# A change to a kernel

A Trainium2 kernel in raw Bass. Each change is traced through the code before it is run; then its result is given, and at the end why.

## The inputs

The reference program's inputs, by name, type and shape:

~~~text
L0_attn_x: float32 [4, 512, 256]
L0_attn_Wq: float32 [256, 256]
L0_attn_Wk: float32 [256, 16]
L0_attn_Wv: float32 [256, 16]
L0_attn_Wo: float32 [256, 256]
L0_ffn_gate_w: float32 [8, 256]
L0_ffn_gate_bias: float32 [8]
L0_ffn_shared_gw: float32 [704, 256]
L0_ffn_shared_dw: float32 [256, 352]
L0_ffn_up_w: float32 [8, 352, 256]
L0_ffn_down_w: float32 [8, 256, 176]
L1_attn_in_proj_w: float32 [1280, 256]
L1_attn_dt_in_proj_w: float32 [128, 256]
L1_attn_dt_proj_w: float32 [512, 128]
L1_attn_dt_proj_b: float32 [512]
L1_attn_conv_w: float32 [512, 4]
L1_attn_conv_b: float32 [512]
L1_attn_A_log: float32 [512, 16]
L1_attn_D: float32 [512]
L1_attn_out_proj_w: float32 [256, 512]
L1_ffn_gate_w: float32 [64, 256]
L1_ffn_gu_w: float32 [64, 128, 256]
L1_ffn_dp_w: float32 [64, 256, 64]
L1_ffn_sh_gate_w: float32 [64, 256]
L1_ffn_sh_up_w: float32 [64, 256]
L1_ffn_sh_down_w: float32 [256, 64]
L1_ffn_sh_gate1_w: float32 [1, 256]
~~~

## The kernel

This version passes the check below. Parts that the changes do not touch are left out, as marked.

~~~python
from contextlib import ExitStack
import concourse.bass as bass
from concourse import mybir
P = 128
ALU = mybir.AluOpType
ACT = mybir.ActivationFunctionType
AX = mybir.AxisListType
F32 = mybir.dt.float32
F32R = mybir.dt.float32r
BF16 = mybir.dt.bfloat16
U32 = mybir.dt.uint32
NEG = -1.0e30
TAKEN = -3.0e38
RING = 2
WSLOTS = 4
# ... lines 16 to 19 left out
    cut = next((e * expert_rows for e in range(1, experts + 1) if lo < e * expert_rows < hi), lo + 64)
    return [(0, cut - lo, min(lo // expert_rows, experts)), (cut - lo, P, min(cut // expert_rows, experts))]
def macaron_kernel(nc, a, out):
    NBATCH, SEQ, C = a["L0_attn_x"].shape
    KT = C // P
# ... lines 25 to 27 left out
    HEADS = C // a["L0_attn_Wk"].shape[1]
    HD = a["L0_attn_Wk"].shape[1]
    SCALE = float(HD) ** -0.5
# ... lines 31 to 42 left out
    DI, NST = a["L1_attn_A_log"].shape
    DXB = 128
    XH = DXB // NST
    REP = DI // DXB
    JT = DI // P
    OZ, OX, OB, OC = 0, DI, 2 * DI, 2 * DI + DXB
    WIN = OC + DI
    TAPS = a["L1_attn_conv_w"].shape[1]
    REC = 2 * KT * P + C
    assert (SEQ, C, KT, NT, HD, NST, JT, REP, H1, TOP0) == (512, 256, 2, 4, 16, 16, 4, 4, 64, 2)
    with ExitStack() as ctx:
# ... lines 54 to 66 left out
        iwh = sb("iwh", [P, RING, SEQ], F32R)
        iwl = sb("iwl", [P, RING, SEQ], F32R)
        bqh = sb("bqh", [2 * NST, JT, SEQ], F32R)
        bql = sb("bql", [2 * NST, JT, SEQ], F32R)
        sel_b = sb("sel_b", [2 * NST, NST, P], F32R)
        sel_c = sb("sel_c", [P, NST, P], F32R)
        w_in = sb("w_in", [P, KT, WIN])
        w_dtin = sb("w_dtin", [P, KT, P])
        w_dt = sb("w_dt", [P, DI])
        w_out = sb("w_out", [P, JT, C])
        wq = sb("wq", [P, KT, C])
        wk = sb("wk", [P, KT, HPT, HD])
        wv = sb("wv", [P, KT, HD])
        wo = sb("wo", [P, KT, C])
# ... lines 81 to 91 left out
        conv_w = sb("conv_w", [P, JT, TAPS])
        conv_b = sb("conv_b", [P, JT])
        dt_b = sb("dt_b", [P, JT])
        d_skip = sb("d_skip", [P, JT])
        a_neg = sb("a_neg", [P, JT, NST])
# ... lines 97 to 110 left out
        XPAD = SEQ + TAPS - 1
        ARENA = RING * XPAD + (NBATCH * KT + 6 * RING + DECAYS + 3) * SEQ
        arena = sb("arena", [P, ARENA])
        wts = [sq[:, c, 1, :] for c in range(RING)]
        def region(at, *dims):
# ... lines 116 to 119 left out
            v = arena[:, at:at + n]
# ... lines 121 to 123 left out
            return v, at + n
        stage, o = region(0, WSLOTS, 3, C)
        st_in, o = region(o, 10, C)
        st_dtin, o = region(o, C)
        st_dt, o = region(o, JT, P)
        st_out, o = region(o, KT, DI)
        st_g0, o = region(o, C)
        st_g1, o = region(o, C)
        outbuf = region(0, 16, C)[0]
# ... lines 133 to 138 left out
        osb, o = region(o, NT, C)
        oT, o = region(o, KT, SEQ)
        est0, o = region(o, RING, 3, C)
        att_end = o
        est1 = sq[:, :, :, :].rearrange("p r k s -> p (r k s)")[:, 0:RING * 3 * C].rearrange("p (u w c) -> p u w c", u=RING, w=3)
# ... lines 144 to 148 left out
        zg, o = region(0, RING, SEQ)
        xpad, o = region(o, RING, XPAD)
        xact, o = region(o, RING, SEQ)
# ... lines 152 to 160 left out
        xns, o = region(o, NBATCH, KT, SEQ)
        assert o == ARENA
        convd = sq[:, :, :, :].rearrange("p r k s -> p (r k s)").rearrange("p (g n) -> p g n", n=P)
        dtx = xpad[:, :, TAPS - 1:XPAD]
        bh_all = xnh[:, :, :, :].rearrange("p r k s -> p (r k) s")
        bl_all = xnl[:, :, :, :].rearrange("p r k s -> p (r k) s")
        dt_in = xn[:, :, :, :].rearrange("p r k s -> p (r k) s")
        ps = ctx.enter_context(nc.psum_tensor("ps", [P, 8, SEQ], F32))
# ... lines 169 to 215 left out
        x_updated = sem("x_updated")
# ... lines 217 to 236 left out
        dt_in_kept = sem("dt_in_kept")
        bq_in = [sem(f"bq_in{j}") for j in range(JT)]
        proj_ready = sem("proj_ready")
        proj_taken = sem("proj_taken")
# ... lines 241 to 250 left out
        c_lo = sem("c_lo")
        b_spread = sem("b_spread")
        c_spread = sem("c_spread")
# ... lines 254 to 258 left out
        y_gated = sem("y_gated")
        y_out = sem("y_out")
        stored = sem("stored")
        past_sp, past_pool, past_pe, past_dve = (sem(f"past_{e}") for e in ("sp", "pool", "pe", "dve"))
# ... lines 263 to 267 left out
        F0A, ATT, F0B, F1A, SSM, F1B = range(6)
        ROUTED = {F0A: 0, F0B: 1, F1A: 2, F1B: 3}
        TILES = {F0A: TILES0, F0B: TILES0, F1A: TILES1, F1B: TILES1}
        FFNS = [F0A, F0B, F1A, F1B]
        PAIRS_OF = NBATCH // 2
        NCONST = 25
        D0 = 18
        D1 = 15
        def tiles_before(layer, pr):
            return sum(PAIRS_OF * TILES[f] for f in FFNS if f < layer) + pr * TILES[layer]
        def slot_uses(layer, s):
            return len([t for t in range(TILES[layer]) if t % WSLOTS == s])
        def slot_count(layer, pr, s):
            return sum(PAIRS_OF * slot_uses(f, s) for f in FFNS if f < layer) + pr * slot_uses(layer, s)
        def ring_uses(layer, s):
            return len([t for t in range(TILES[layer]) if t % RING == s])
        def ring_count(layer, pr, s):
            return sum(PAIRS_OF * ring_uses(f, s) for f in FFNS if f < layer) + pr * ring_uses(layer, s)
        def dve_route_before(layer, chunk):
            n = 0
            for f in FFNS:
                if f < layer:
                    n = n + NBATCH * (D0 if f in (F0A, F0B) else D1)
            return n + chunk * (D0 if layer in (F0A, F0B) else D1)
        def ROUTED_EXP(layer, chunk):
            return ROUTED[layer] * NBATCH + chunk
        def x_before(layer):
# ... lines 295 to 304 stand in the diff
        def weight_pieces(g):
            if g == TILES0:
                return [(0, H1, a["L1_ffn_sh_gate_w"], a["L1_ffn_sh_up_w"], a["L1_ffn_sh_down_w"])]
            found, r, end = [], g * P, min(g * P + P, ROWS0)
            up, down = a["L0_ffn_up_w"], a["L0_ffn_down_w"]
            shared, sdown = a["L0_ffn_shared_gw"], a["L0_ffn_shared_dw"]
            while r < end:
                e = min(r // H0, E0)
                i = r - e * H0
                m = min((H0 if e < E0 else HS) - i, end - r)
                if e < E0:
                    w = up[e, i:i + m, :], up[e, H0 + i:H0 + i + m, :], down[e, :, i:i + m]
                else:
                    w = shared[HS + i:HS + i + m, :], shared[i:i + m, :], sdown[:, i:i + m]
                found.append((r - g * P, r - g * P + m, *w))
                r += m
            return found
        def padding(g):
            return {TILES0 - 1: ROWS0 - P * (TILES0 - 1), NPREP - 1: H1}.get(g, P)
        def stage_count(g):
            return 48 * sum(len(weight_pieces(x)) for x in range(g % WSLOTS, g + 1, WSLOTS))
        @block.sync
        def _(sp):
            xr = a["L0_attn_x"].rearrange("b (t p) c -> p (b t) c", p=P)
            sp.dma_start(xnat[:, :].rearrange("p (t c) -> p t c", c=C), xr[:, 0:8, :]).then_inc(x_loaded, 16)
            sp.dma_start(xnat2[:, :].rearrange("p (t c) -> p t c", c=C), xr[:, 8:16, :]).then_inc(x_loaded, 16)
# ... lines 331 to 357 left out
            sp.sem_inc(route_stored, 16 * RING)
            for s in range(WSLOTS):
                sp.sem_inc(e_stored[s], 16)
            def route_out(layer, c, chunk, routed):
                sp.wait_ge(route_kept, routed + 1)
                sp.sem_inc(past_sp, 1)
# ... lines 364 to 366 left out
            def load_record(layer, t, s, g):
                src = wrec0 if layer in (F0A, F0B) else wrec1
                sp.wait_ge(down_done, 2 * (g - WSLOTS + 1) + RING)
                sp.sem_inc(past_sp, 1)
                sp.dma_start(wslot[:, s, :, :].rearrange("p h w -> p (h w)").bitcast(F32), src[bass.ds(t, 1), :, :].rearrange("t p w -> (t p) w")).then_inc(wrec_in[s], 16)
            def load_routing(pr, r, g, pieces):
                sp.wait_ge(weighted, 2 * (g - RING + 1) + RING)
                sp.sem_inc(past_sp, 1)
# ... lines 375 to 377 left out
            def ffn(layer):
                n = TILES[layer]
                with sp.Fori(0, PAIRS_OF) as pr:
                    base = tiles_before(layer, pr)
                    sp.wait_ge(down_done, 2 * base + RING)
                    sp.sem_inc(past_sp, 1)
# ... lines 384 to 389 left out
                    sp.sem_inc(past_sp, 1)
# ... lines 391 to 409 left out
            def expert_records():
                gu, dp = a["L1_ffn_gu_w"], a["L1_ffn_dp_w"]
                sp.wait_ge(xn_ready, KT * NBATCH * (ATT + 1))
                with sp.Fori(0, PAIRS // WSLOTS) as h:
                    for u in range(WSLOTS):
                        E = WSLOTS * h + u
                        sp.wait_ge(e_turned, E + 1)
                        sp.sem_inc(past_sp, 1)
# ... lines 418 to 424 left out
                    for u in range(WSLOTS):
                        E = WSLOTS * h + u
                        sp.wait_ge(e_lo, E + 2)
                        sp.sem_inc(past_sp, 1)
# ... lines 429 to 432 left out
            def ssm():
                def move_b(b, j):
                    rows = slice(2 * NST * j, 2 * NST * (j + 1))
# ... lines 436 to 438 left out
                for j in range(JT):
                    move_b(0, j)
                sp.wait_ge(b_lo, NBATCH)
                with sp.Fori(0, NBATCH - 1) as b:
                    for j in range(JT):
                        sp.wait_ge(bx_done, STEPS * b + NST * (j + 1) + RING)
                        sp.sem_inc(past_sp, 1)
# ... lines 446 to 457 left out
        def turned_groups():
            groups = []
            for b in range(NBATCH):
                half = (xnat if b < 2 else xnat2).rearrange("p (t c) -> p t c", c=C)
# ... lines 462 to 464 left out
            for r in range(0, 10, 2):
                srcs = [(st_in[:, r + q, k * P:k * P + P], (2 * k + q) * P) for k in range(KT) for q in range(2)]
                whole = lambda v: v[:, 0:SEQ].rearrange("p (k n) -> p k n", k=KT)
                if r < JT:
                    copies = [(w_in[:, :, OZ + r * P:OZ + r * P + 2 * P], whole)]
                elif r == JT:
                    xrep = w_in[:, :, OX:OX + DI].rearrange("p k (h r n) -> p k h r n", h=XH, r=REP)
# ... lines 472 to 474 left out
                    copies.append((w_in[:, :, OB:OB + DXB], lambda v: whole(v)[:, :, P:2 * P]))
                else:
                    copies = [(w_in[:, :, OC + (r - 6) * P:OC + (r - 4) * P], whole)]
                groups.append((srcs, P, copies))
            groups.append(([(st_dtin[:, k * P:k * P + P], k * P) for k in range(KT)], P,
                           [(w_dtin[:, :, :], lambda v: v[:, 0:C].rearrange("p (k n) -> p k n", k=KT))]))
            groups.append(([(st_dt[:, j, :], j * P) for j in range(JT)], P, [(w_dt[:, :], lambda v: v[:, 0:DI])]))
            for h in range(2):
                srcs = [(st_out[:, k, (2 * h + j) * P:(2 * h + j + 1) * P], (2 * j + k) * P)
                        for j in range(2) for k in range(KT)]
                groups.append((srcs, P, [(w_out[:, 2 * h:2 * h + 2, :],
# ... lines 486 to 500 left out
        def _(pool):
            done = [0]
            def link(ins):
                done[0] += 1
                ins.then_inc(consts, 1)
                pool.wait_ge(consts, done[0])
            selt = arena[:, 8192:8192 + NST * P]
            selt_b = arena[:, 8192 + NST * P:8192 + 2 * NST * P]
# ... lines 509 to 511 left out
            link(pool.memset(ones[:], 1.0 / C))
# ... lines 513 to 526 left out
            link(pool.affine_select(out=selt.rearrange("p (n h m) -> p n h m", n=NST, h=HPT),
                                    in_=selt.rearrange("p (n h m) -> p n h m", n=NST, h=HPT),
                                    compare_op=ALU.not_equal, fill=1.0, base=0,
                                    pattern=[[1, NST], [NST, HPT], [0, NST]], channel_multiplier=-1))
            link(pool.tensor_copy(sel_c[:, :, :].rearrange("p n m -> p (n m)"), selt))
            link(pool.memset(selt_b, 0.0))
            link(pool.affine_select(out=selt_b.rearrange("p (n h m) -> p n h m", n=NST, h=2),
                                    in_=selt_b.rearrange("p (n h m) -> p n h m", n=NST, h=2),
                                    compare_op=ALU.not_equal, fill=1.0, base=0,
                                    pattern=[[1, NST], [NST, 2], [0, 64]], channel_multiplier=-1))
            link(pool.tensor_copy(sel_b[:, :, :].rearrange("p n m -> p (n m)"), selt_b[0:2 * NST, :]))
            assert done[0] == NCONST
# ... lines 539 to 546 left out
            pool.sem_inc(weighted, RING)
            pool.sem_inc(y_added, RING)
            pool.sem_inc(y_gated, 1)
# ... lines 550 to 566 left out
            def ssm():
                def times_x(N, r):
                    pool.wait_ge(proj_taken, JOBS * N + 3 + RING)
                    pool.wait_ge(dt_done, N + 1)
                    pool.tensor_tensor(dtx[:, r, :], dt[:, r, :], xact[:, r, :], ALU.mult).then_inc(dtx_done, 1)
                times_x(0, 0)
                with pool.Fori(0, NBATCH) as b:
                    for j in range(JT):
                        J, r = JT * b + j, j % RING
                        pool.wait_ge(skip_set, J + 1)
                        for n in range(NST):
                            s = STEPS * b + NST * j + n
                            pool.wait_ge(hc_done, s + 1 + RING)
                            pool.wait_ge(y_added, s + RING)
                            pool.tensor_tensor(xact[:, r, :], xact[:, r, :], hc[:, n % RING, :], ALU.add).then_inc(y_added, 1)
                            if n == POOL_AT["dtx"]:
                                times_x(J + 1, (j + 1) % RING)
                        pool.wait_ge(y_added, NST * J + NST + RING)
                        pool.tensor_tensor(xact[:, r, :], xact[:, r, :], zg[:, r, :], ALU.mult).then_inc(y_gated, 1)
            def attention():
                pool.wait_ge(xn_ready, KT * NBATCH * (ATT + 1))
                pool.tensor_copy(xn[:, 0, :, :], xns[:, 0, :, :]).then_inc(xn_copied, 1)
                with pool.Fori(0, NBATCH - 1) as b:
                    pool.wait_ge(qkv_ready, 4 * b + 4)
                    pool.sem_inc(past_pool, 1)
                    pool.tensor_copy(xn[:, 0, :, :], xns[:, b + 1, :, :]).then_inc(xn_copied, 1)
# ... lines 593 to 599 left out
        def _(pe):
            pe.wait_ge(consts, NCONST)
            for n, (srcs, rows, _) in enumerate(TURNED):
# ... lines 603 to 608 left out
                for src, at in srcs:
                    last = pe.transpose(ps[:, 4 + n % RING, at:at + rows], src, ident[0:rows, 0:rows])
                last.then_inc(m_turned, 1)
            for g in range(NPREP):
                s, bank = g % WSLOTS, 2 * (g % RING)
# ... lines 614 to 617 left out
                for w in range(2):
                    for k in range(KT):
                        pe.transpose(ps[:, bank, (2 * k + w) * P:(2 * k + w + 1) * P], stage[:, s, w, k * P:k * P + P], ident[:])
                for k in range(KT):
                    last = pe.transpose(ps[:, bank + 1, k * P:k * P + P], stage[:, s, 2, k * P:k * P + P], ident[:])
                last.then_inc(rec_turned, 1)
            pe.sem_inc(down_done, RING)
            pe.sem_inc(e_turned, WSLOTS)
            pe.sem_inc(c_spread, RING)
            pe.sem_inc(route_turned, 1)
            pe.sem_inc(prob_turned, RING)
            pe.sem_inc(pv_done, RING)
            def product(bank, pairs, start=True, stop=True):
                for n, (w, v) in enumerate(pairs):
                    last = pe.matmul(bank, w, v, start=start and n == 0, stop=stop and n == len(pairs) - 1)
                return last
            def normalise(layer, b, c, x_count):
                R = layer * NBATCH + b
                pe.wait_ge(x_updated, x_count + 1)
                product(ps[:, 4 + c, :], [(ones[:], xT[:, k, b, :]) for k in range(KT)]).then_inc(mean_ready, 1)
                return R
            def variance(R, c):
                pe.wait_ge(squared, R + 1)
                product(ps[:, 6 + c, :], [(ones[:], sq[:, c, k, :]) for k in range(KT)]).then_inc(var_ready, 1)
            def normalise_all(layer):
                for b in range(0, NBATCH, 2):
                    if b:
                        pe.wait_ge(centred, KT * (layer * NBATCH + b))
                    Rs = [normalise(layer, b + c, c, x_before(layer)) for c in range(2)]
# ... lines 647 to 650 left out
            def route(layer, R, c, routed):
                gw, E = (gw0, E0) if layer in (F0A, F0B) else (gw1, R1)
                pe.wait_ge(xn_ready, KT * (R + 1))
                for i in range(NT):
                    last = product(ps[:, 2 + c, i * E:i * E + E],
                                   [(xn[:, c, k, i * P:i * P + P], gw[:, k, :]) for k in range(KT)])
                last.then_inc(logits_ready, 1)
            def route_turn(layer, c, routed):
                rows = R0 if layer in (F0A, F0B) else R1
                pe.wait_ge(route_ready, routed + 2)
                for i in range(NT):
                    last = pe.transpose(ps[0:rows, c, i * P:i * P + P], wr[:, i, 0:rows], ident[:])
                last.then_inc(route_turned, 1)
            def gate_up(q, c, s):
                pe.wait_ge(silu_done, q + 1)
                for w, bank, free, ready in ((0, 4 + c, silu_done, gate_ready), (1, 6 + c, prod_done, up_ready)):
                    if w:
                        pe.wait_ge(prod_done, q + 1)
                    pairs = []
                    for k in range(KT):
                        at = slice((2 * k + w) * P, (2 * k + w + 1) * P)
                        pairs += [(wslot[:, s, 0, at], xnh[:, c, k, :]), (wslot[:, s, 0, at], xnl[:, c, k, :]),
                                  (wslot[:, s, 1, at], xnh[:, c, k, :])]
                    product(ps[:, bank, :], pairs).then_inc(ready, 1)
            def down(q, c, s, start=False, stop=False):
                pe.wait_ge(hid_lo, q + 1 + RING)
                for k in range(KT):
                    at = slice(2 * KT * P + k * P, 2 * KT * P + k * P + P)
                    for n, (w, v) in enumerate(((wslot[:, s, 0, at], iwh[:, c, :]), (wslot[:, s, 0, at], iwl[:, c, :]),
                                                (wslot[:, s, 1, at], iwh[:, c, :]))):
                        last = pe.matmul(ps[:, 2 * c + k, :], w, v, start=start and n == 0, stop=stop and n == 2,
                                         skip_group_check=True)
                last.then_inc(down_done, 1)
            def ffn(layer):
                n = TILES[layer]
                with pe.Fori(0, PAIRS_OF) as pr:
                    base = tiles_before(layer, pr)
                    Rs = [normalise(layer, 2 * pr + c, c, x_before(layer)) for c in range(2)]
                    for c in range(2):
                        variance(Rs[c], c)
                    pe.wait_ge(x_updated, x_before(layer) + 2 * KT * pr + 1)
# ... lines 692 to 718 left out
            def attention():
# ... lines 720 to 722 left out
                with pe.Fori(0, NBATCH) as b:
                    pe.wait_ge(xn_copied, b + 1)
                    product(ps[:, 2, :], [(wk[:, k, :, :].rearrange("p m d -> p (m d)"), xn[:, 0, k, :]) for k in range(KT)]).then_inc(qkv_ready, 1)
                    pe.wait_ge(e_lo, EPB * b + 1)
                    for m in range(KT):
                        product(ps[:, m, :], [(wq[:, k, m * P:m * P + P], xn[:, 0, k, :]) for k in range(KT)]).then_inc(qkv_ready, 1)
                    for i in range(NT):
                        last = product(ps[:, 3, i * HD:i * HD + HD],
                                       [(xn[:, 0, k, i * P:i * P + P], wv[:, k, :]) for k in range(KT)])
                    last.then_inc(qkv_ready, 1)
# ... lines 733 to 735 left out
                    def scores(u):
                        U = NU * b + u
                        pe.wait_ge(prob_ready, U + 1)
                        for i, h, at, n in UNITS[u]:
                            pe.matmul(ps[:, 4 + u % RING, at * P:(at + n) * P], qT[:, h // HPT, i * P:i * P + P],
                                      kpad[:, h % HPT, 0:n * P], start=True, stop=False)
                            last = pe.matmul(ps[:, 4 + u % RING, (at + n - 1) * P:(at + n) * P], identb[:], maskb[:],
                                             start=False, stop=True)
                        last.then_inc(score_ready, 1)
                    def turn(u):
# ... lines 746 to 748 left out
                        for m in range(NT):
                            last = pe.transpose(ps[:, 6 + u % RING, m * P:m * P + P], prob[:, u % RING, m * P:m * P + P], ident[:])
                        last.then_inc(prob_turned, 1)
                    def values(u):
                        U = NU * b + u
                        pe.wait_ge(probT_kept, U + 1 + RING)
                        for i, h, at, n in UNITS[u]:
                            col = (i % 2) * C + h * HD
                            last = product(ps[:, 2 + i // 2, col:col + HD],
                                           [(probT[:, u % RING, (at + m) * P:(at + m + 1) * P], vt[:, m, :]) for m in range(n)])
                        last.then_inc(pv_done, 1)
                    def turn_experts(i):
# ... lines 761 to 766 left out
                        for k in range(KT):
                            last = pe.transpose(ps[:, 1, k * P:k * P + P], estage[s][:, 2, k * P:k * P + P], ident[:])
                        last.then_inc(e_turned, 1)
                    for u in range(NU + 3):
                        if u < NU:
                            scores(u)
                        if u < NU and u % PER_PAIR == 1:
                            turn_experts(u // PER_PAIR)
                        if 2 <= u < NU + 2:
                            turn(u - 2)
                        if u >= 3:
                            values(u - 3)
                    pe.wait_ge(o_normed, 2 * (b + 1))
                    for m in range(KT):
                        for i in range(NT):
                            last = pe.transpose(ps[:, 4 + m, i * P:i * P + P], osb[:, i, m * P:m * P + P], ident[:])
                        last.then_inc(o_turned, 1)
                    pe.wait_ge(o_kept, KT * (b + 1))
                    for k in range(KT):
                        last = product(ps[:, 6 + k, :], [(wo[:, m, k * P:k * P + P], oT[:, m, :]) for m in range(KT)])
                    last.then_inc(attn_out, 1)
            def ssm():
                normalise_all(SSM)
                for b in range(NBATCH):
                    if b >= 2:
                        pe.wait_ge(b_lo, b - 1)
                        pe.wait_ge(dt_in_kept, b - 1)
# ... lines 794 to 832 stand in the diff
                            s = STEPS * b + NST * j + n
                            pe.wait_ge(bx_done, s + 1)
# ... lines 835 to 846 stand in the diff
            pe.wait_ge(small_loaded, 160)
            ffn(F0A)
            attention()
            ffn(F0B)
            ffn(F1A)
            ssm()
            ffn(F1B)
            pe.wait_ge(x_updated, x_before(6) + 1)
            for g in range(8):
                if g >= RING:
                    pe.wait_ge(out_kept, g - RING + 1)
                for i in range(2):
                    t = 2 * g + i
                    for k in range(KT):
                        last = pe.transpose(ps[:, g % RING, i * C + k * P:i * C + k * P + P],
                                            xT[:, k, t // NT, (t % NT) * P:(t % NT + 1) * P], ident[:])
                last.then_inc(out_turned, 1)
        @block.scalar
        def _(act):
            with nc.allow_non_contiguous_dma(reason="columns of 512 parameters, once"):
                act.dma_start(bias0[:], a["L0_ffn_gate_bias"].rearrange("(o e) -> o e", o=1).broadcast_to([P, E0])).then_inc(small_loaded, 16)
                act.dma_start(conv_w[:], a["L1_attn_conv_w"].rearrange("(j p) k -> p j k", p=P)).then_inc(small_loaded, 16)
                act.dma_start(conv_b[:], a["L1_attn_conv_b"].rearrange("(j p) -> p j", p=P)).then_inc(small_loaded, 16)
                act.dma_start(dt_b[:], a["L1_attn_dt_proj_b"].rearrange("(j p) -> p j", p=P)).then_inc(small_loaded, 16)
# ... lines 871 to 878 left out
            for g in range(NPREP):
                s, bank = g % WSLOTS, 2 * (g % RING)
# ... lines 881 to 883 left out
                act.activation(wslot[:, s, 0, :], ps[:, bank:bank + 2, :].rearrange("p k s -> p (k s)")[:, 0:REC],
                               ACT.Copy).then_inc(rec_hi, 1)
            act.sem_inc(silu_done, RING)
            act.sem_inc(proj_taken, RING)
            act.sem_inc(prob_ready, RING)
            def spread(layer, b, cs, into=None):
# ... lines 890 to 893 left out
                for c in cs:
                    act.wait_ge(var_ready, R[c] + 1)
                    act.activation(sq[:, c, 0, :], ps[:, 6 + c, :], ACT.Ln, bias=epsc[:, 0:1]).then_inc(log_done, 1)
# ... lines 897 to 900 left out
            def spread_all(layer):
                for b in range(0, NBATCH, 2):
                    if b:
                        act.wait_ge(xn_ready, KT * (layer * NBATCH + b))
                    spread(layer, b, (0, 1), [xns[:, b + c, :, :] for c in range(2)])
            def silu(q, c):
                act.wait_ge(gate_ready, q + 1)
                act.wait_ge(prod_done, q + 1)
                act.activation(gact[:, c, :], ps[:, 4 + c, :], ACT.Silu).then_inc(silu_done, 1)
            def hidden_hi(q, c):
                act.wait_ge(weighted, q + 1 + RING)
                act.wait_ge(down_done, q + 1)
                act.activation(iwh[:, c, :], iw[:, c, :], ACT.Copy).then_inc(hid_hi, 1)
            def ffn(layer):
                n = TILES[layer]
                with act.Fori(0, PAIRS_OF) as pr:
                    base = tiles_before(layer, pr)
                    R = spread(layer, 2 * pr, (0, 1))
                    for c in range(2):
                        act.wait_ge(xn_ready, KT * (R[c] + 1))
                        act.activation(xnh[:, c, :, :], xn[:, c, :, :], ACT.Copy).then_inc(xn_hi, 1)
# ... lines 922 to 932 left out
                    for c in range(2):
# ... lines 934 to 937 left out
                        act.activation(wts[c][0:rows, :], ps[0:rows, c, :], ACT.Copy).then_inc(route_kept, 1)
                    act.activation(tiny[:, 0:1], epsc[:, 0:1], ACT.Silu)
# ... lines 940 to 943 left out
            def attention():
                spread_all(ATT)
                with act.Fori(0, NBATCH) as b:
                    for m in range(KT):
                        act.wait_ge(qkv_ready, 4 * b + m + 2)
                        act.activation(qT[:, m, :], ps[:, m, :], ACT.Copy).then_inc(q_kept, 1)
                    act.wait_ge(qkv_ready, 4 * (b + 1))
                    act.activation(vt[:, :, :], ps[:, 3, 0:NT * HD].rearrange("p (i d) -> p i d", i=NT), ACT.Copy).then_inc(v_kept, 1)
                    act.wait_ge(inv_ready, b + 1)
                    for u in range(NU):
                        U, r = NU * b + u, u % RING
                        act.wait_ge(negmax, U + 1)
                        act.wait_ge(prob_turned, U + 1)
                        for p, (i, h, at, n) in enumerate(UNITS[u]):
                            last = act.activation(prob[:, r, at * P:(at + n) * P], ps[:, 4 + r, at * P:(at + n) * P], ACT.Exp,
                                                  bias=nb[:, r, p:p + 1], scale=SCALE, accum_out=psums[:, i, h:h + 1])
                        last.then_inc(prob_ready, 1)
                        if u % PER_PAIR == 2:
                            i = u // PER_PAIR
                            act.wait_ge(e_turned, EPB * b + i + 1 + WSLOTS)
                            act.wait_ge(e_stored[i % WSLOTS], 16 * (EPB // WSLOTS * b + i // WSLOTS) + 16)
                            act.activation(wslot[:, i % WSLOTS, 0, :], ps[:, 0:2, :].rearrange("p k s -> p (k s)")[:, 0:REC],
                                           ACT.Copy).then_inc(e_hi, 1)
                    for m in range(KT):
                        act.wait_ge(o_turned, KT * b + m + 1)
                        act.activation(oT[:, m, :], ps[:, 4 + m, :], ACT.Copy).then_inc(o_kept, 1)
            def ssm():
                spread_all(SSM)
                for b in range(NBATCH):
                    act.wait_ge(b_ready, b + 1)
                    act.activation(bh_all[:, b, :], ps[:, (2 * b) % 4, :], ACT.Copy).then_inc(b_hi, 1)
                    act.wait_ge(dt_in_ready, b + 1)
# ... lines 976 to 1001 stand in the diff
                    act.wait_ge(dt_abs, N + 1)
                    act.activation(sp_e, sp_e, ACT.Exp, scale=-1.0).then_inc(dt_exp, 1)
                def log_one(N):
                    act.wait_ge(dt_one, N + 1)
                    act.activation(sp_l, sp_1, ACT.Ln).then_inc(dt_log, 1)
                for m in range(JOBS):
                    take(0, m, 0, 0, False)
                exp_abs(0, 0, False)
                log_one(0)
                act.activation(tiny[:, 1:2], epsc[:, 0:1], ACT.Exp)
                with act.Fori(0, NBATCH) as b:
                    for j in range(JT):
                        J, r = JT * b + j, j % RING
                        N, rn, jn = J + 1, (j + 1) % RING, (j + 1) % JT
                        act.wait_ge(dt_done, J + 1)
                        for n in range(NST):
                            s = STEPS * b + NST * j + n
                            act.wait_ge(scanned, s + 1)
                            act.activation(da[:, n % DECAYS, :], dt[:, r, :], ACT.Exp, scale=a_neg[:, j, n:n + 1]).then_inc(decay_ready, 1)
# ... lines 1021 to 1038 stand in the diff
            ffn(F1A)
            ssm()
            ffn(F1B)
        @block.vector
        def _(dve):
            dve.sem_inc(rec_lo, RING)
            dve.sem_inc(e_lo, 1)
            dve.sem_inc(x_updated, 1)
            dve.sem_inc(prod_done, RING)
            dve.sem_inc(hid_lo, RING)
            dve.sem_inc(probT_kept, RING)
            dve.sem_inc(inv_ready, 1)
            dve.sem_inc(route_ready, 1)
            dve.sem_inc(bx_done, RING)
            dve.sem_inc(hc_done, RING)
            dve.sem_inc(scanned, DECAYS)
            dve.wait_ge(small_loaded, 160)
            for k in range(KT):
                dve.tensor_copy(wk[:, k, 1:HPT, :], wk[:, k, 0:1, :].broadcast_to([P, HPT - 1, HD])).then_inc(small_ready, 1)
            dve.wait_ge(a_ready, 1)
            dve.tensor_scalar(a_neg[:], a_neg[:], -1.0, None, ALU.mult).then_inc(small_ready, 1)
            for n, (_, rows, copies) in enumerate(TURNED):
                dve.wait_ge(m_turned, n + 1)
                for dst, view in copies:
                    last = dve.tensor_copy(dst, view(ps[:, 4 + n % RING, :]))
                last.then_inc(m_kept, 1)
            for g in range(NPREP):
                s, bank = g % WSLOTS, 2 * (g % RING)
                dve.wait_ge(rec_hi, g + 1)
                dve.tensor_tensor(wslot[:, s, 1, :], ps[:, bank:bank + 2, :].rearrange("p k s -> p (k s)")[:, 0:REC],
# ... lines 1069 to 1081 left out
            def normalise_all(layer):
                for b in range(0, NBATCH, 2):
                    normalise(layer, b, (0, 1), [xns[:, b + c, :, :] for c in range(2)])
            def route(layer, chunk, c):
                routed = ROUTED[layer] * NBATCH + chunk
                start = dve_route_before(layer, chunk)
                done = [0]
                def link(ins):
                    done[0] += 1
                    ins.then_inc(route_dve, 1)
                    return ins
                def after():
                    dve.wait_ge(route_dve, start + done[0])
                dve.wait_ge(logits_ready, routed + 1)
                if layer in (F0A, F0B):
                    E = E0
                    dve.wait_ge(route_exp, ROUTED_EXP(layer, chunk) + 1)
                    link(dve.tensor_scalar(ex[:, :, 0:E], ex[:, :, 0:E], 1.0, None, ALU.add))
# ... lines 1100 to 1102 left out
                    link(dve.tensor_tensor(mk[:, :, 0:E], lg[:, :, 0:E], bias0[:, :].unsqueeze(1).broadcast_to([P, NT, E]), ALU.add))
                    after()
                    dve.sem_inc(past_dve, 1)
# ... lines 1106 to 1108 left out
                    dve.sem_inc(past_dve, 1)
# ... lines 1110 to 1118 left out
                    link(dve.tensor_tensor(ex[:, :, 0:E], ex[:, :, 0:E], mk[:, :, 0:E], ALU.add))
# ... lines 1120 to 1122 left out
                else:
                    E = E1
                    link(dve.tensor_copy(lg[:, :, :], ps[:, 2 + c, 0:NT * R1].rearrange("p (i e) -> p i e", i=NT)))
                    after()
                    dve.sem_inc(past_dve, 1)
# ... lines 1128 to 1130 left out
                    dve.sem_inc(past_dve, 1)
# ... lines 1132 to 1139 left out
                    link(dve.tensor_scalar(ex[:, :, E:R1], ex[:, :, E:R1], 1.0, None, ALU.add))
                    after()
                link(dve.tensor_reduce(rsum[:, :], ex[:, :, 0:E], AX.X, ALU.add))
# ... lines 1143 to 1152 left out
                assert done[0] == (D0 if layer in (F0A, F0B) else D1), done
# ... lines 1154 to 1158 left out
            def hidden_lo(q, c):
                dve.wait_ge(hid_hi, q + 1)
                dve.wait_ge(down_done, q + 1)
                dve.tensor_tensor(iwl[:, c, :], iw[:, c, :], iwh[:, c, :], ALU.subtract).then_inc(hid_lo, 1)
            def ffn(layer):
                n = TILES[layer]
                with dve.Fori(0, PAIRS_OF) as pr:
# ... lines 1166 to 1177 left out
                    for c in range(2):
                        for k in range(KT):
                            x = xT[:, k, 2 * pr + c, :]
                            dve.scalar_tensor_tensor(x, ps[:, 2 * c + k, :], 0.5, x, ALU.mult, ALU.add).then_inc(x_updated, 1)
            def attention():
                normalise_all(ATT)
                with dve.Fori(0, NBATCH) as b:
# ... lines 1185 to 1187 left out
                    for u in range(NU + 2):
                        U, r = NU * b + u, u % RING
                        if u < NU:
                            dve.wait_ge(score_ready, U + 1)
                            S = ps[:, 4 + r, :]
                            if len(UNITS[u]) == 1:
                                last = dve.tensor_reduce(mx[:, r, 0:1], S, AX.X, ALU.max)
                                np_ = 1
                            elif UNITS[u][1][3] == 2:
                                last = dve.tensor_reduce(mx[:, r, :], S.rearrange("p (h k) -> p h k", h=2), AX.X, ALU.max)
                                np_ = 2
                            else:
                                dve.tensor_reduce(mx[:, r, 0:1], S[:, 0:3 * P], AX.X, ALU.max)
                                last = dve.tensor_reduce(mx[:, r, 1:2], S[:, 3 * P:SEQ], AX.X, ALU.max)
                                np_ = 2
                            last.then_inc(max_found, 1)
# ... lines 1204 to 1215 left out
                                              wslot[:, i % WSLOTS, 0, :], ALU.subtract).then_inc(e_lo, 1)
                    dve.wait_ge(prob_ready, NU * (b + 1) + RING)
                    dve.reciprocal(pinv[:, :, :], psums[:, :, :]).then_inc(inv_ready, 1)
                    dve.wait_ge(pv_done, NU * (b + 1) + RING)
                    dve.wait_ge(inv_ready, b + 2)
                    for m in range(2):
                        dve.tensor_tensor(osb[:, 2 * m:2 * m + 2, :].rearrange("p i (h d) -> p (i h) d", d=HD),
                                          ps[:, 2 + m, :].rearrange("p (g d) -> p g d", d=HD),
                                          pinv[:, 2 * m:2 * m + 2, :].rearrange("p i h -> p (i h)").unsqueeze(2).broadcast_to([P, 2 * HEADS, HD]),
                                          ALU.mult).then_inc(o_normed, 1)
                    dve.wait_ge(attn_out, b + 1)
                    for k in range(KT):
                        x = xT[:, k, b, :]
                        dve.tensor_tensor(x, ps[:, 6 + k, :], x, ALU.add).then_inc(x_updated, 1)
            def ssm():
                dve.memset(xpad[:, :, 0:TAPS - 1], 0.0)
                dve.memset(xact[:, (JT - 1) % RING, :], 0.0)
                normalise_all(SSM)
                for b in range(NBATCH):
                    dve.wait_ge(b_hi, b + 1)
                    dve.tensor_tensor(bl_all[:, b, :], ps[:, (2 * b) % 4, :], bh_all[:, b, :], ALU.subtract).then_inc(b_lo, 1)
                dve.wait_ge(xn_ready, KT * NBATCH * (SSM + 1))
                for j in range(JT):
# ... lines 1239 to 1245 stand in the diff
                    dve.tensor_scalar(sp_1, sp_e, 1.0, None, ALU.add).then_inc(dt_one, 1)
                    dve.wait_ge(dt_one, N + 1)
                    dve.scalar_tensor_tensor(sp_e, sp_1, -1.0, sp_e, ALU.add, ALU.subtract).then_inc(dt_lost, 1)
                def softplus_sum(N, r):
                    dve.wait_ge(dt_log, N + 1)
                    dve.scalar_tensor_tensor(dt[:, r, :], dt[:, r, :], 0.0, sp_l, ALU.max, ALU.add).then_inc(dt_sum, 1)
                def softplus_done(N, r):
                    dve.wait_ge(dt_sum, N + 1)
                    dve.wait_ge(dt_lost, N + 1)
                    dve.tensor_tensor(dt[:, r, :], dt[:, r, :], sp_e, ALU.subtract).then_inc(dt_done, 1)
                def add_out(J, b):
                    for k in range(KT):
                        x = xT[:, k, b, :]
                        dve.wait_ge(y_out, KT * J + k + 1)
                        dve.wait_ge(x_updated, x_before(SSM) + KT * J + 1)
                        dve.tensor_tensor(x, ps[:, 6 + k, :], x, ALU.add).then_inc(x_updated, 1)
                split_c(0, 0)
                one_plus(0)
                softplus_sum(0, 0)
                softplus_done(0, 0)
                with dve.Fori(0, NBATCH) as b:
                    for j in range(JT):
                        J, r = JT * b + j, j % RING
                        N, rn, jn = J + 1, (j + 1) % RING, (j + 1) % JT
                        def read_out(n):
                            s = STEPS * b + NST * j + n
                            dve.wait_ge(scanned, s + 1 + DECAYS)
                            dve.wait_ge(c_spread, s + 1 + RING)
                            dve.wait_ge(y_added, s + 1)
                            dve.tensor_tensor(hc[:, n % RING, :], hst[:, n % RING, :], ps[:, 2 + n % RING, :], ALU.mult).then_inc(hc_done, 1)
                        dve.wait_ge(dtx_done, J + 1)
                        for n in range(NST):
                            s, q = STEPS * b + NST * j + n, n % RING
                            dve.wait_ge(b_spread, s + 1)
                            dve.wait_ge(scanned, s - 1 + DECAYS)
                            dve.tensor_tensor(bx[:, q, :], dtx[:, r, :], ps[:, q, :], ALU.mult).then_inc(bx_done, 1)
# ... lines 1282 to 1286 left out
                            dve.tensor_tensor_scan(hst[:, q, :], da[:, n % DECAYS, :], bx[:, q, :], 0.0, ALU.mult, ALU.add).then_inc(scanned, 1)
                            if n == DVE_AT["add"]:
                                add_out(J, b if j else (b + NBATCH - 1) % NBATCH)
                            if n == DVE_AT["C"]:
                                split_c(N, rn)
                            if n == DVE_AT["one"]:
                                one_plus(N)
                            if n == DVE_AT["sum"]:
                                softplus_sum(N, rn)
                            if n == DVE_AT["done"]:
                                softplus_done(N, rn)
                        read_out(NST - 1)
                add_out(NBATCH * JT, NBATCH - 1)
# ... lines 1300 to 1322 left out
~~~

## The check

Each version is built for the chip and then run in the instruction-level simulator with its race detector on. The run must end, and the outputs must be finite and agree with the reference within bounds. A version can fail by a data race, a semaphore race, a deadlock, NaN or inf, wrong values, a read of memory that it has not written, or a refusal by the build. The simulator fills memory that was never written with NaN and refuses most reads of bytes that still belong to an earlier tile.

## Change 1, to the kernel above

~~~diff
--- before.py
+++ after.py
@@ -295,10 +295,12 @@
             return KT * NBATCH * layer + (KT * (NBATCH * (JT - 1) + 1) if layer > SSM else 0)
         JOBS = 5
         PROJ_BANK = (4, 5, 4, 5, 4)
-        PE_AT = {"x": 1, "put": 2, "C": 3, "conv": 6, "z": 8, "dt": 9}
-        ACT_AT = {"x": 4, "C": 5, "conv": 9, "dt": 11, "log": 15, "skip": 2}
-        POOL_AT = {"dtx": 14}
-        DVE_AT = {"add": 3, "C": 6, "one": 11, "sum": 13, "done": 14}
+        PARTS = (1, KT, TAPS, KT, KT)
+        JOB_NAMES = ("dt", "x", "conv", "C", "z")
+        PE_AT = {"dt": 0, "x": 1, "put": 3, "conv": 5, "C": 9, "z": 11}
+        ACT_AT = {"skip": 2, "dt": 3, "x": 5, "log": 7, "conv": 12, "C": 12, "z": 14}
+        POOL_AT = {"dtx": 13}
+        DVE_AT = {"add": 5, "one": 6, "sum": 8, "done": 9, "C": 12}
         STEPS = JT * NST
         NPREP = TILES0 + 1
         EPB = PAIRS // NBATCH
@@ -794,39 +796,42 @@
                     pe.wait_ge(xn_ready, KT * (SSM * NBATCH + b + 1))
                     product(ps[:, (2 * b) % 4, :], [(w_in[:, k, OB:OB + P], xns[:, b, k, :]) for k in range(KT)]).then_inc(b_ready, 1)
                     product(ps[:, (2 * b + 1) % 4, :], [(w_dtin[:, k, :], xns[:, b, k, :]) for k in range(KT)]).then_inc(dt_in_ready, 1)
-                def project(N, m, b, j):
-                    pe.wait_ge(proj_taken, JOBS * N + max(m, 1) + 1)
-                    if m == 3:
-                        pe.wait_ge(c_lo, N + 1)
-                    if m == 4:
-                        pe.wait_ge(dt_in_kept, NBATCH)
-                    pe.sem_inc(past_pe, 1)
-                    if m == 2:
-                        pairs = [(convd[:, TAPS * j + k, :], xpad[:, j % RING, k:k + SEQ]) for k in range(TAPS)]
-                    elif m == 4:
-                        pairs = [(w_dt[:, j * P:(j + 1) * P], dt_in[:, b, :])]
+                def project(N, m, b, j, part):
+                    if part == 0:
+                        pe.wait_ge(proj_taken, JOBS * N + max(m, 1) + 1)
+                        if m == 0:
+                            pe.wait_ge(dt_in_kept, NBATCH)
+                        if m == 2:
+                            pe.wait_ge(proj_taken, JOBS * N + 2 + RING)
+                        pe.sem_inc(past_pe, 1)
+                    if m == 0:
+                        w, v = w_dt[:, j * P:(j + 1) * P], dt_in[:, b, :]
+                    elif m == 2:
+                        w, v = convd[:, TAPS * j + part, :], xpad[:, j % RING, part:part + SEQ]
                     else:
-                        at = {0: OX, 1: OC, 3: OZ}[m] + j * P
-                        pairs = [(w_in[:, k, at:at + P], xns[:, b, k, :]) for k in range(KT)]
-                    product(ps[:, PROJ_BANK[m], :], pairs).then_inc(proj_ready, 1)
-                def put_out(J, j):
-                    pe.wait_ge(y_gated, J + 1)
-                    pe.wait_ge(x_updated, x_before(SSM) + KT * J + 1)
-                    for k in range(KT):
-                        pe.matmul(ps[:, 6 + k, :], w_out[:, (j - 1) % JT, k * P:k * P + P], xact[:, (j - 1) % RING, :]).then_inc(y_out, 1)
+                        at = {1: OX, 3: OC, 4: OZ}[m] + j * P
+                        w, v = w_in[:, part, at:at + P], xns[:, b, part, :]
+                    last = pe.matmul(ps[:, PROJ_BANK[m], :], w, v, start=part == 0, stop=part == PARTS[m] - 1,
+                                     skip_group_check=True)
+                    if part == PARTS[m] - 1:
+                        last.then_inc(proj_ready, 1)
+                def put_out(J, j, k):
+                    if k == 0:
+                        pe.wait_ge(y_gated, J + 1)
+                        pe.wait_ge(x_updated, x_before(SSM) + KT * J + 1)
+                    pe.matmul(ps[:, 6 + k, :], w_out[:, (j - 1) % JT, k * P:k * P + P], xact[:, (j - 1) % RING, :]).then_inc(y_out, 1)
                 pe.wait_ge(diagonals, JT * TAPS)
                 pe.wait_ge(centred, KT * NBATCH * (SSM + 1))
                 pe.wait_ge(log_done, NBATCH * (SSM + 1))
                 for m in range(JOBS):
-                    project(0, m, 0, 0)
+                    for part in range(PARTS[m]):
+                        project(0, m, 0, 0, part)
                 pe.wait_ge(b_lo, NBATCH)
                 with pe.Fori(0, NBATCH) as b:
                     after = (b + 1) % NBATCH
                     for j in range(JT):
                         J = JT * b + j
                         ahead = (J + 1, b, j + 1) if j < JT - 1 else (J + 1, after, 0)
-                        def job(m):
-                            project(ahead[0], m, ahead[1], ahead[2])
                         pe.wait_ge(bq_in[j], 32 * b + 32)
                         pe.wait_ge(c_lo, J + 1)
                         for n in range(NST):
@@ -835,12 +840,13 @@
                             product(ps[:, n % RING, :], [(sel_b[:, n, :], bqh[:, j, :]), (sel_b[:, n, :], bql[:, j, :])]).then_inc(b_spread, 1)
                             pe.wait_ge(hc_done, s + 1)
                             product(ps[:, 2 + n % RING, :], [(sel_c[:, n, :], iwh[:, j % RING, :]), (sel_c[:, n, :], iwl[:, j % RING, :])]).then_inc(c_spread, 1)
-                            for m, name in enumerate(("x", "C", "conv", "z", "dt")):
-                                if n == PE_AT[name]:
-                                    job(m)
-                            if n == PE_AT["put"]:
-                                put_out(J, j)
-                put_out(NBATCH * JT, 0)
+                            for m, name in enumerate(JOB_NAMES):
+                                if 0 <= n - PE_AT[name] < PARTS[m]:
+                                    project(ahead[0], m, ahead[1], ahead[2], n - PE_AT[name])
+                            if 0 <= n - PE_AT["put"] < KT:
+                                put_out(J, j, n - PE_AT["put"])
+                for k in range(KT):
+                    put_out(NBATCH * JT, 0, k)
             pe.wait_ge(small_ready, 3)
             pe.wait_ge(m_kept, len(TURNED))
             pe.wait_ge(rec_lo, NPREP + RING)
@@ -976,26 +982,27 @@
                     act.activation(dt_in[:, b, :], ps[:, (2 * b + 1) % 4, :], ACT.Copy).then_inc(dt_in_kept, 1)
                 def take(N, m, r, j, ring):
                     act.wait_ge(proj_ready, JOBS * N + m + 1)
+                    bank = ps[:, PROJ_BANK[m], :]
                     if m == 0:
+                        act.activation(dt[:, r, :], bank, ACT.Identity, bias=dt_b[:, j:j + 1]).then_inc(proj_taken, 1)
+                    elif m == 1:
                         if ring:
                             act.wait_ge(bx_done, NST * (N - 1) + RING)
-                        act.activation(xpad[:, r, TAPS - 1:XPAD], ps[:, 4, :], ACT.Copy).then_inc(proj_taken, 1)
-                    elif m == 1:
-                        if ring:
-                            act.wait_ge(c_spread, NST * (N - 1) + RING)
-                        act.activation(iwh[:, r, :], ps[:, 5, :], ACT.Copy).then_inc(proj_taken, 1)
+                        act.activation(xpad[:, r, TAPS - 1:XPAD], bank, ACT.Copy).then_inc(proj_taken, 1)
                     elif m == 2:
                         if ring:
                             act.wait_ge(y_out, KT * N)
-                        act.activation(xact[:, r, :], ps[:, 4, :], ACT.Silu, bias=conv_b[:, j:j + 1]).then_inc(proj_taken, 1)
+                        act.activation(xact[:, r, :], bank, ACT.Silu, bias=conv_b[:, j:j + 1]).then_inc(proj_taken, 1)
                     elif m == 3:
                         if ring:
+                            act.wait_ge(c_spread, NST * (N - 1) + RING)
+                        act.activation(iwh[:, r, :], bank, ACT.Copy).then_inc(proj_taken, 1)
+                    else:
+                        if ring:
                             act.wait_ge(y_gated, N)
-                        act.activation(zg[:, r, :], ps[:, 5, :], ACT.Silu).then_inc(proj_taken, 1)
-                    else:
-                        act.activation(dt[:, r, :], ps[:, 4, :], ACT.Identity, bias=dt_b[:, j:j + 1]).then_inc(proj_taken, 1)
+                        act.activation(zg[:, r, :], bank, ACT.Silu).then_inc(proj_taken, 1)
                 def exp_abs(N, r, ring):
-                    act.wait_ge(proj_taken, JOBS * N + JOBS + RING)
+                    act.wait_ge(proj_taken, JOBS * N + 1 + RING)
                     if ring:
                         act.wait_ge(dt_done, N)
                     act.activation(sp_e, dt[:, r, :], ACT.Abs).then_inc(dt_abs, 1)
@@ -1021,18 +1028,19 @@
                             if n == ACT_AT["skip"]:
                                 act.wait_ge(dtx_done, J + 1)
                                 act.activation(xact[:, r, :], xact[:, r, :], ACT.Copy, scale=d_skip[:, j:j + 1]).then_inc(skip_set, 1)
+                            if n == ACT_AT["dt"]:
+                                take(N, 0, rn, jn, True)
+                                exp_abs(N, rn, True)
                             if n == ACT_AT["x"]:
-                                take(N, 0, rn, jn, True)
-                            if n == ACT_AT["C"]:
                                 take(N, 1, rn, jn, True)
+                            if n == ACT_AT["log"]:
+                                log_one(N)
                             if n == ACT_AT["conv"]:
                                 take(N, 2, rn, jn, True)
+                            if n == ACT_AT["C"]:
                                 take(N, 3, rn, jn, True)
-                            if n == ACT_AT["dt"]:
+                            if n == ACT_AT["z"]:
                                 take(N, 4, rn, jn, True)
-                                exp_abs(N, rn, True)
-                            if n == ACT_AT["log"]:
-                                log_one(N)
             ffn(F0A)
             attention()
             ffn(F0B)
@@ -1239,7 +1247,7 @@
                     for k in range(TAPS):
                         dve.tensor_scalar(convd[:, TAPS * j + k, :], ident[:], conv_w[:, j, k:k + 1], None, ALU.mult).then_inc(diagonals, 1)
                 def split_c(N, r):
-                    dve.wait_ge(proj_taken, JOBS * N + 2 + RING)
+                    dve.wait_ge(proj_taken, JOBS * N + 4 + RING)
                     dve.tensor_tensor(iwl[:, r, :], ps[:, 5, :], iwh[:, r, :], ALU.subtract).then_inc(c_lo, 1)
                 def one_plus(N):
                     dve.wait_ge(dt_exp, N + 1)
~~~

### Trace

1. The diff, hunk by hunk.
 - Schedule tables: jobs become dt, x, conv, C, z; `PARTS = (1, KT, TAPS, KT, KT)`; with `PROJ_BANK` unchanged the banks are dt 4, x 5, conv 4, C 5, z 4.
 - PE `project`/`put_out`: one matmul per call; `c_lo` wait removed, `proj_taken` wait added for conv; banks 4 to 7.
 - PE loop: parts spread over n; epilogue calls `put_out` per k.
 - ACT `take`: indices remapped to dt, xpad, xact, iwh, zg; `exp_abs` waits for job 0 only.
 - ACT loop: positions moved.
 - DVE `split_c`: waits for four jobs instead of two.

2. Do the parts tile each job? PE steps are dt 0; x 1,2; put 3,4; conv 5 to 8; C 9,10; z 11,12. Job order is 0 to 4, so `proj_ready` reaches 5N+m+1 exactly when job m ends. `take` waits `JOBS * N + m + 1`, and ACT takes dt 3, x 5, conv 12, C 12, z 14, the same order. The conv and C tests at n=12 are in that order in the code. Counts agree.

3. Do interleaved accumulations damage each other? Between conv parts at n=5..8 the PE writes banks 0/1 (`b_spread`) and 2/3 (`c_spread`); put uses 6/7 before that. The Trainium skill's PSUM page says a starting matmul clears bits only in its own 2 KiB bank and quadrants. Bank 4 gets only conv in that interval, bank 5 only x or C in theirs. `start=part == 0` and the stop on the last part are right; dt has one part, so both hold. `skip_group_check=True` is already an argument of `down`. Closed.

4. Bank reuse on PE. `proj_taken` starts at 2, so `JOBS * N + max(m, 1) + 1` means taken >= 5N + max(m,1) - 1.
 - dt, N=1: value 7, five taken, so z(0) has left bank 4.
 - x: also 7; C(0) has left bank 5 by ACT. DVE also reads bank 5 in `split_c`. Is that read closed now that the `c_lo` wait left `project`? `pe.wait_ge(c_lo, J + 1)` at the top of each j, with N = J+1, means split N-1 is done. At J=0 it is 1, split 0; at J=15 it is 16. Closed by that line.
 - conv: dt taken (8), and the added wait `JOBS * N + 2 + RING` = 9 means x taken, so xpad is filled.
 - C: 9, so x has left bank 5.
 - z: 10, so conv has left bank 4. Nothing else reads bank 4.

5. Prologue, N=0. The waits are 2, 2, 3 and 4, 4, 5; ACT takes each in turn. The former dt job's `dt_in_kept` wait moves to m == 0. `diagonals`, `centred` and `log_done` precede the first write to banks 4/5 as before, and the dt buffer is written only after `proj_ready`. The pad columns of xpad are set before the diagonals on DVE. Closed.

6. SBUF reuse in the takes, for J=5, N=6, rn=0.
 - dt[0]: earlier readers are job 4's decays on ACT itself, and Pool and DVE work of job 4. `dt_done` J+1 was awaited at the start of J, and `dtx_done` J+1 at n=2. Could the ACT write at n=3 overtake the decays of job 4? ACT's own `scanned` wait at n=3 of J=5 asks for 84, which with the initial 4 means that scan 79 is done; that scan is fed by the last such read, the decay at n=15 of J=4, and waits for it. Ordered.
 - xpad[0]: `bx_done` >= 16·5+2 means every bx of J=4 is done.
 - xact[0]: `y_out` >= 12, both puts of J=5, which read `xact[:, (j-1) % RING]` = slot 0.
 - iwh[0]: `c_spread` >= 82, all spreads of J=4.
 - zg[0]: `y_gated` >= 6, initial 1 plus gates 0 to 4.

7. Softplus. `exp_abs` waits `JOBS * N + 1 + RING`, which is exactly dt taken; `dt_done` N frees `sp_e`. Then one (DVE 6), log (ACT 7), sum (DVE 8), done (DVE 9). `sp_l` and `sp_1` were consumed before that same `dt_done`. Pool `times_x` waits `JOBS * N + 3 + RING`: dt, x, conv, so xact is ready and the conv matmuls have finished with xpad; `dt_done` N+1 covers dt. The unchanged constant remains correct because conv is still the third job.
 `split_c` waits +4+RING: dt, x, conv, C taken. Bank 5 then still holds C, since the next x waits for `c_lo` (step 4). Its iwl target is free because take C waited for the spreads of J-1.

8. Put. At n=3 the wait `y_gated` J+1 covers gate J-1, and `x_updated` x_before + 2J + 1 means earlier adds are done; k=1 at n=4 needs no new wait, being later on PE. DVE add at n=5 awaits `y_out` 2J+k+1 separately for each bank. At J=0 slot 1 holds the memset zeros. The epilogue at J=16 uses slot 1 and w_out[3], the last gated job, and awaits `y_gated` 17.

9. Deadlock, walked through one j. PE 0 dt needs z of N-1, ACT 14 of the preceding j. ACT 3 needs PE 0; ACT 5 needs PE 2; PE 5 needs ACT 5; ACT 12 needs PE 8, 10 and put at 4; PE 11 needs conv from ACT 12. Is PE 11 blocked against ACT 12? ACT's decay 12 needs an earlier scan only (`scanned` starts at DECAYS), and PE has issued the spreads of step 11 before z. DVE 6 needs ACT 3, ACT 7 needs DVE 6, DVE 8 needs ACT 7: the chain advances. DVE 12 needs C at ACT 12, whose decay 12 precedes it. Pool 13 needs ACT 12 and DVE 9; the hc for 15 needs only add 13, issued before `times_x`. Put at PE 3 needs gate J-1, which follows the last `read_out` of J-1, not work of J. No cycle in the printed lines; lines 1282 to 1286 are left out.

10. Exit to F1B. z(16) is now the last reader of bank 4, at ACT n=14 of J=15, and no PE wait names its `proj_taken`. Can F1B's mean matmul hit bank 4 early? Its `x_updated` count needs the final add, which needs put, gate 15, hc 15 and scan 15, fed by decay 15. That decay follows take z on ACT's FIFO. Attention already relies on a last ACT increment for a group (`last.then_inc(prob_ready, 1)`). Ordered.

11. Operands: no new engine/memory pairing; ACT reads PSUM, PE writes PSUM, sizes unchanged, no added storage. The riskiest access is x into bank 5 without its own `c_lo` wait, closed by the wait at the top of j. Second is the exit read of bank 4, closed through decay 15. The forecast is a pass, with residual doubt over the unprinted DVE lines.

Verdict before the run: it passes the check (chance of passing: 87 in 100).

### Result

The version passed the check.

## Why change 1 passed

A near version deadlocked:

~~~text
DeadlockException: Deadlock detected!
simulate(): machine quiescent with 21 timeline(s) still parked — deadlock:
  core 0 I-1172: parked on SemWait { wait: SyncWait { sync_type: semaphore, id: 205, ant_name: Some("bx_done"), wait_mode: sem_ge_reg, wait_value: None, wait_reg: Some("SP_tmp_1169") }, receive_overhead_ns: 0 }
  core 0 I-1879: parked on SemWait { wait: SyncWait { sync_type: semaphore, id: 190, ant_name: Some("proj_taken"), wait_mode: sem_ge_imm, wait_value: Some(5), wait_reg: None }, receive_overhead_ns: 8 }
[cut]
~~~

From that version to this one:

~~~diff
--- before.py
+++ after.py
@@ -802,6 +802,4 @@
                         if m == 0:
                             pe.wait_ge(dt_in_kept, NBATCH)
-                        if m == 1:
-                            pe.wait_ge(c_lo, N + 1)
                         if m == 2:
                             pe.wait_ge(proj_taken, JOBS * N + 2 + RING)
~~~

The weakest place is bank 5, where job x of N overwrites the C of N-1 that `split_c` may still be reading. The change drops the `c_lo` wait inside `project`. What keeps the order is `pe.wait_ge(c_lo, J + 1)` at the top of each j: the job projected there is N = J+1, so split N-1 has finished. This rule comes from the code.

The near version kept `pe.wait_ge(c_lo, N + 1)` on m == 1. That asks for split N itself, but `split_c` waits for `JOBS * N + 4 + RING`, so C of the same N must be taken, and PE issues C only after x. In the prologue x(0) waits for `c_lo` 1, split 0 waits for `proj_taken` 6, and `proj_taken` stops at 3 (RING plus dt).

The message fits: an immediate wait for `proj_taken` 5 is parked, likely `times_x(0, 0)` on Pool (0 + 3 + RING). The `bx_done` wait on an SP register is a follower. The PE wait on `c_lo` is not in the printed part of the message.

In the original kernel the same wait stood on z, which came after C, so it could be met.

On a chip. No chip run of this version is shown, and a pass in the simulator leaves that open.

The trace in hindsight. The forecast was right. Step 4 decided it: it asked who still reads bank 5 once the `c_lo` wait is gone from `project`, and closed it with the wait at the top of j, at 1 for J=0 and 16 for J=15. The pass settles, for the simulator, the doubt over the unprinted DVE lines named in steps 9 and 11, and the bank 4 exit order of step 10. Step 9 rested partly on those left-out lines.

To carry over. When jobs that share a PSUM bank are reordered, recompute each wait that guards the bank: it must prove the previous user's last reader done, by naming it or through a chain of other waits as in step 10, and that reader must not depend on a job the waiting queue issues later.
